# A change to a kernel

A Trainium2 kernel in raw Bass. Each change is traced through the code before it is run; then its result is given, and at the end why.

## The inputs

The reference program's inputs, by name, type and shape:

~~~text
x: float32 [16, 512, 256]
adj: float32 [16, 512, 512]
L0_gnn_W1: float32 [256, 256]
L0_gnn_b1: float32 [256]
L0_gnn_W2: float32 [256, 256]
L0_gnn_b2: float32 [256]
L0_gnn_W3: float32 [256, 256]
L0_gnn_b3: float32 [256]
L1_gnn_Wq: float32 [256, 256]
L1_gnn_bq: float32 [256]
L1_gnn_Wk: float32 [256, 256]
L1_gnn_bk: float32 [256]
L1_gnn_Wv: float32 [256, 256]
L1_gnn_bv: float32 [256]
L1_gnn_Wo: float32 [256, 256]
L1_gnn_bo: float32 [256]
~~~

## The kernel

This version passes the check below. Parts that the changes do not touch are left out, as marked.

~~~python
from contextlib import ExitStack
import numpy as np
import concourse.bass as bass
from concourse import mybir
F32 = mybir.dt.float32
F32R = mybir.dt.float32r
ALU = mybir.AluOpType
ACT = mybir.ActivationFunctionType
P = 128
HEADS = 8
EPS = 1e-5
ADJ_T, AX, H1, S2, H2, S3, OUT3, X_T, K0, Q0, V, K1, Q1 = 0, 4, 6, 8, 10, 12, 14, 18, 20, 21, 22, 24, 25
JOBS = 26
JOB_BANKS = 3
BANK = [(j + (j >= X_T)) % JOB_BANKS for j in range(JOBS)]
PARTS = [2 if j in (AX, AX + 1, H2, H2 + 1) else 1 for j in range(JOBS)]
PLAN = {
    0: [(0, 0), (1, 0)], 1: [(2, 0), (3, 0)],
    2: [(AX, 0)], 3: [(AX, 1)], 5: [(AX + 1, 0)], 6: [(AX + 1, 1)],
    7: [(H1, 0)], 8: [(H1 + 1, 0)],
    10: [(S2, 0)], 11: [(S2 + 1, 0)],
    12: [(H2, 0)], 14: [(H2, 1)], 15: [(H2 + 1, 0)], 16: [(H2 + 1, 1)],
    18: [(S3, 0)], 19: [(S3 + 1, 0)],
    20: [(OUT3, 0)], 21: [(OUT3 + 1, 0)], 22: [(OUT3 + 2, 0)], 23: [(OUT3 + 3, 0)],
    25: [(X_T, 0), (X_T + 1, 0)],
    26: [(K0, 0)], 27: [(Q0, 0)], 28: [(V, 0)], 29: [(V + 1, 0)], 30: [(K1, 0)], 31: [(Q1, 0)],
}
assert [x for i in sorted(PLAN) for x in PLAN[i]] == [(j, k) for j in range(JOBS) for k in range(PARTS[j])]
RELU_JOBS = (H1, H1 + 1, H2, H2 + 1)
VECTOR_ONLY = (*range(OUT3, X_T), V, V + 1)
SCALAR_JOBS = [j for j in range(JOBS) if j not in VECTOR_ONLY]
EXP_LAG, TRANSPOSE_LAG = 1, 4
RINV_LAG, PV_LAG, CTX_LAG, WO_LAG, Y2_LAG, STATS2_LAG, NORM2_LAG = 6, 9, 9, 10, 11, 11, 12
NORM1_LAG = 1
SPLIT_X_SLOTS, LO_OF_X_SLOTS = (9, 13), (11, 14, 17, 18)
RESIDUAL_SLOTS, X_WITH_BIAS_SLOTS = (6, 10, 12, 15), (25, 26, 27, 29)
DRAIN_SLOTS = NORM2_LAG - 3
def gcn_attention_kernel(nc, x, adj, W1, b1, W2, b2, W3, b3, Wq, bq, Wk, bk, Wv, bv, Wo, bo, out):
    B, N, F = x.shape
    NT, FC = N // P, F // P
    DH = F // HEADS
    GROUP = P // DH
    GROUPS = HEADS // GROUP
    SLOTS = HEADS * NT
    STEPS = SLOTS // GROUP
    TERMS = P // DH
    assert (NT, FC, DH, GROUP, GROUPS, TERMS) == (4, 2, 32, 4, 2, 4)
    SCORE_SCALE = 2.0 * DH ** -0.5
    STACK_DMAS = 2 * TERMS
    MASKED = 4
    ACT_COPIES = 3
# ... lines 52 to 54 left out
    with ExitStack() as ctx:
        def sb(name, shape, dt=F32):
            return ctx.enter_context(nc.sbuf_tensor(name, shape, dt))
        def sem(name):
            return ctx.enter_context(nc.semaphore(name))
        ident = sb("ident", [P, P])
# ... lines 61 to 83 left out
        w_gcn = [sb(f"w_gcn_{k}", [P, 3, FC, F], F32R) for k in "hl"]
        w_qkv = [sb(f"w_qkv_{k}", [P, 3, FC, F], F32R) for k in "hl"]
        w_o = sb("w_o", [P, FC, F])
        b_cols = sb("b_cols", [P, 4, FC])
        b_rows = sb("b_rows", [P, 3, F])
# ... lines 89 to 101 left out
        minus_half = sb("minus_half", [P, 2])
        staged = probsT[:, :, :, :].rearrange("p a h n -> p (a h n)")[:, 0:7 * FC * F]\
            .rearrange("p (w c f) -> p w c f", w=7, c=FC)
        b_staged = masked[0:2 * FC, :, 0:P]
        b_by_feature = masked[0:2 * FC, 0, P:2 * P]
        def ps(name):
            return ctx.enter_context(nc.psum_tensor(name, [P, N], F32))
        score_ps = [ps("score0"), ps("score1")]
        turn_ps = [ps("turn0"), ps("turn1")]
        ctx_ps = ps("ctx_ps")
        ctx_acc, rinv_ps, wo_ps = ctx_ps[:, 0:P], ctx_ps[:, P:2 * P], ctx_ps[:, 2 * P:2 * P + F]
        job_ps = [ps(f"job{k}") for k in range(JOB_BANKS)]
        w_loaded = sem("w_loaded")
        ident_zero, ident_ready = sem("ident_zero"), sem("ident_ready")
        b_ordered = sem("b_ordered")
        w_turned, w_hi, w_ready = sem("w_turned"), sem("w_hi"), sem("w_ready")
        x_loaded, adj_loaded = sem("x_loaded"), sem("adj_loaded")
        mask_loaded = [sem(f"mask_loaded{t}") for t in range(NT)]
        stack_ready = [sem(f"stack_ready{g}") for g in range(GROUPS)]
        v_ready = [sem(f"v_ready{g}") for g in range(GROUPS)]
        out_stored = [sem(f"out_stored{k}") for k in range(2)]
        x_hi, x_lo, xb_ready, res_ready = sem("x_hi"), sem("x_lo"), sem("xb_ready"), sem("res_ready")
        job_made, job_hi, job_done = sem("job_made"), sem("job_hi"), sem("job_done")
        hid_hi = sem("hid_hi")
        stats1_ready, mv1_ready = sem("stats1_ready"), sem("mv1_ready")
        ve1_ready, rstd1_ready, xn_ready = sem("ve1_ready"), sem("rstd1_ready"), sem("xn_ready")
        scores_made, masked_ready, shift_ready = sem("scores_made"), sem("masked_ready"), sem("shift_ready")
        probs_ready, turned = sem("probs_ready"), sem("turned")
        copied_act, copied_dve = sem("copied_act"), sem("copied_dve")
        rinv_raw, rinv_ready, pv_made, rinvT_ready, ctx_ready = (
            sem("rinv_raw"), sem("rinv_ready"), sem("pv_made"), sem("rinvT_ready"), sem("ctx_ready"))
        wo_made, y2_ready, stats2_ready, mv2_ready = (
            sem("wo_made"), sem("y2_ready"), sem("stats2_ready"), sem("mv2_ready"))
        ve2_ready, rstd2_ready, out_ready = sem("ve2_ready"), sem("rstd2_ready"), sem("out_ready")
        def exists(graph):
            b, off = graph
            return not isinstance(b, int) or 0 <= b + off < B
        def due(graph, per_graph, count):
            b, off = graph
            n = b * per_graph + (off * per_graph + count)
            return None if isinstance(n, int) and n <= 0 else n
        def held(eng, value):
            return eng.to_reg(value) if value is not None and not isinstance(value, int) else value
        def ago(b, slot, lag):
            return ((b, 0), slot - lag) if slot >= lag else ((b, -1), slot - lag + SLOTS)
        def iterations(eng, iteration, last_looped):
            iteration(-1)
            iteration(0)
            with eng.Fori(1, last_looped + 1) as b:
                iteration(b)
            for b in range(last_looped + 1, B):
                iteration(b)
            iteration(B)
        def slots(b):
            return range(DRAIN_SLOTS if isinstance(b, int) and b == B else SLOTS)
        def jobs_in(slot):
            return [j for j, part in PLAN.get(slot, []) if part == PARTS[j] - 1]
        def last_in_bank(j):
            return max(k if k < j else k - JOBS for k in range(JOBS) if k != j and BANK[k] == BANK[j])
        def scalar_count(j):
            return sum(k <= j for k in SCALAR_JOBS)
        def act_copies(slot):
            return ACT_COPIES * (slot // GROUP) + min(slot % GROUP, ACT_COPIES)
        def split_target(j):
            if j < AX:
                return [t[:, j, :] for t in adjT]
            if j < H1:
                return [t[:, (j - AX) * N:(j - AX + 1) * N] for t in prod]
            if S2 <= j < H2:
                return [t[:, (j - S2) * N:(j - S2 + 1) * N] for t in prod]
            if S3 <= j < OUT3:
                return [t[:, (j - S3) * N:(j - S3 + 1) * N] for t in prod]
            if X_T <= j < K0:
                return [t[:, j - X_T, :] for t in hids]
            raise ValueError(j)
        block = ctx.enter_context(nc.Block())
        @block.sync
        def _(sp):
            for n, w in enumerate((W1, W2, W3, Wq, Wk, Wv, Wo)):
                sp.dma_start(staged[:, n, :, :], w.rearrange("(c p) f -> p c f", p=P)).then_inc(w_loaded, 16)
            sp.dma_start(x_in[:], x_v[0]).then_inc(x_loaded, 16)
            sp.dma_start(adj_in[:], adj_v[0]).then_inc(adj_loaded, 16)
            for n, v in enumerate((b1, b2, bq, bk)):
                sp.dma_start(b_staged[FC * (n % 2):FC * (n % 2 + 1), n // 2, :], v.rearrange("(c p) -> c p", p=P)).then_inc(w_loaded, 16)
            for n, v in enumerate((b3, bv, bo)):
                sp.dma_start(b_rows[:, n, :], v.partition_broadcast(P)).then_inc(w_loaded, 16)
            def load_adj(b):
                if exists((b, 2)):
                    n = held(sp, due((b, 1), JOBS, ADJ_T + NT))
                    sp.wait_ge(ident_ready, 1)
                    sp.wait_ge(job_made, n)
                    sp.dma_start(adj_in[:], adj_v[b + 2]).then_inc(adj_loaded, 16)
            def load_x(b):
                if exists((b, 3)):
                    for used in (x_lo, xb_ready):
                        n = held(sp, due((b, 2), NT, NT))
                        sp.wait_ge(ident_ready, 1)
                        sp.wait_ge(used, n)
                    sp.dma_start(x_in[:], x_v[b + 3]).then_inc(x_loaded, 16)
            def load_mask(b, t):
                if exists((b, 1)):
                    if (n := held(sp, due((b, 0), SLOTS, SLOTS - (NT - 1 - t) * GROUP))) is not None:
                        sp.wait_ge(ident_ready, 1)
                        sp.wait_ge(masked_ready, n)
                    sp.dma_start(mask[:, t, :], adj_v[b + 1, :, t, :]).then_inc(mask_loaded[t], 16)
            def stack_group(b, g, t):
                if exists((b, 1)):
                    n = held(sp, due((b, 1), JOBS, {"k": (K0, K1), "q": (Q0, Q1)}[t][g] + 1))
                    sp.wait_ge(ident_ready, 1)
                    sp.wait_ge(job_done, n)
                    if (n := held(sp, due((b, 0), SLOTS, SLOTS // GROUPS * (g + 1)))) is not None:
                        sp.wait_ge(ident_ready, 1)
                        sp.wait_ge(scores_made, n)
                    for term in range(TERMS):
# ... lines 216 to 219 left out
            def copy_v(b, g):
                if exists((b, 1)):
                    n = held(sp, due((b, 1), JOBS, V + 2))
                    sp.wait_ge(ident_ready, 1)
                    sp.wait_ge(job_done, n)
                    if (n := held(sp, due((b, 0), STEPS, NT * (g + 1)))) is not None:
                        sp.wait_ge(ident_ready, 1)
                        sp.wait_ge(pv_made, n)
                    cols = slice(g * P, (g + 1) * P)
                    sp.dma_start(v_use[:, :, cols], v_new[:, :, cols]).then_inc(v_ready[g], 16)
            def store(graph, t):
                if exists(graph):
                    b, off = graph
                    n = held(sp, due(graph, NT, t + 1))
                    sp.wait_ge(ident_ready, 1)
                    sp.wait_ge(out_ready, n)
                    sp.dma_start(out_v[b + off, :, t, :], out_sb[:, t % 2, :]).then_inc(out_stored[t % 2], 16)
            def iteration(b):
                load_mask_of_previous = not isinstance(b, int) or b >= 0
                if load_mask_of_previous:
                    stack_group(b - 1, 1, "k")
                    store((b, -1), 1)
                    stack_group(b - 1, 1, "q")
                    load_mask(b - 1, NT - 1)
                    store((b, -1), 2)
                load_adj(b)
                if load_mask_of_previous:
                    copy_v(b - 1, 1)
                    store((b, -1), 3)
                if isinstance(b, int) and b == B:
                    return
                load_mask(b, 0)
                load_mask(b, 1)
                stack_group(b, 0, "k")
                stack_group(b, 0, "q")
                load_mask(b, 2)
                store((b, 0), 0)
                copy_v(b, 0)
                load_x(b)
            load_x(-2)
            iterations(sp, iteration, B - 4)
            for k in range(2):
                n = held(sp, due((B - 1, 0), 16 * NT // 2, 16 * NT // 2))
                sp.wait_ge(ident_ready, 1)
                sp.wait_ge(out_stored[k], n)
        @block.tensor
        def _(pe):
            def three(dst, lhs, rhs, chunks, part=0, parts=1, sources=None):
                for c in range(chunks // parts * part, chunks // parts * (part + 1)):
                    if sources is not None:
                        graph, of_chunk = sources
                        pe.wait_ge(job_done, due(graph, JOBS, of_chunk[c] + 1))
                    for i, j in ((0, 0), (0, 1), (1, 0)):
                        last = pe.matmul(dst, lhs(i, c), rhs(j, c), start=(c == 0 and i + j == 0),
                                         stop=(c == chunks - 1 and i == 1))
                return last
            axT_part = [t[:].rearrange("p (c n) -> p c n", c=FC) for t in prod]
            sup_part = [t[:].rearrange("p (t f) -> p t f", t=NT) for t in prod]
            pe.wait_ge(w_loaded, 16 * 14)
            pe.wait_ge(ident_ready, 1)
            for n, bank in enumerate((*job_ps, score_ps[0])):
                for e in range(FC):
                    for c in range(FC):
                        last = pe.transpose(bank[:, (FC * e + c) * P:(FC * e + c + 1) * P],
                                            staged[:, 3 + n, c, e * P:(e + 1) * P], ident[:])
                last.then_inc(w_turned, 1)
            pe.transpose(score_ps[1][:, 0:2 * FC], b_staged[:, 0, :], ident[0:2 * FC, 0:2 * FC])
            pe.wait_ge(b_ordered, 1)
            pe.transpose(score_ps[1][:, 2 * FC:4 * FC], b_by_feature,
                         ident[0:2 * FC, 0:2 * FC]).then_inc(w_turned, 1)
            def job(b, j, part):
                graph = (b, 1)
                if not exists(graph):
                    return
                bank = job_ps[BANK[j]]
                if part == 0 and (n := due(graph, JOBS, last_in_bank(j) + 1)) is not None:
                    pe.wait_ge(job_done, n)
                if j == ADJ_T:
                    pe.wait_ge(adj_loaded, due(graph, 16, 16))
                by_chunk = {AX: (0, 1, 2, 3), H1: (AX, AX + 1), S2: (H1, H1 + 1), H2: (S2, S2, S2 + 1, S2 + 1),
                            S3: (H2, H2 + 1), OUT3: (S3, S3, S3 + 1, S3 + 1), K0: (X_T, X_T + 1)}.get(j)
                sources = None if by_chunk is None else (graph, by_chunk)
                if j < AX:
                    for t in range(NT):
                        last = pe.transpose(bank[:, t * P:(t + 1) * P],
                                            adj_in[:, t, j * P:(j + 1) * P], ident[:])
                elif j < H1:
                    if j == AX and part == 0:
                        pe.wait_ge(x_hi, due(graph, 2, 2))
                        pe.wait_ge(x_lo, due(graph, NT, NT))
                    f = j - AX
                    last = three(bank[:], lambda i, m: xs[i][:, m, f * P:(f + 1) * P],
                                 lambda i, m: adjT[i][:, m, :], NT, part, PARTS[j], sources)
                elif j < S2:
                    f = j - H1
                    last = three(bank[:], lambda i, c: w_gcn[i][:, 0, c, f * P:(f + 1) * P],
                                 lambda i, c: axT_part[i][:, c, :], FC, sources=sources)
                elif j < H2 or S3 <= j < OUT3:
# ... lines 318 to 349 left out
                if part == PARTS[j] - 1:
                    last.then_inc(job_made, 1)
            def scores(b, i):
                graph = (b, 0)
                if not exists(graph):
                    return
                step, h = divmod(i, GROUP)
                g, t = divmod(step, NT)
                if i % (SLOTS // GROUPS) == 0:
                    pe.wait_ge(stack_ready[g], due(graph, 16 * STACK_DMAS, 16 * STACK_DMAS))
                if (n := due(graph, SLOTS, i - 1)) is not None:
                    pe.wait_ge(masked_ready, n)
                head = GROUP * g + h
                pe.matmul(score_ps[i % 2][:], stack["q"][:, head, t * P:(t + 1) * P],
                          stack["k"][:, head, :], start=True, stop=True).then_inc(scores_made, 1)
            def turn(b, i):
                graph, k = ago(b, i, TRANSPOSE_LAG)
                if not exists(graph):
                    return
                pe.wait_ge(probs_ready, due(graph, SLOTS, k + 1))
                if (k - 2) % GROUP < ACT_COPIES:
                    if (n := due(graph, ACT_COPIES * STEPS, act_copies(k - 1))) is not None:
                        pe.wait_ge(copied_act, n)
                else:
                    if (n := due(graph, STEPS, (k - 1) // GROUP)) is not None:
                        pe.wait_ge(copied_dve, n)
                for c in range(NT):
                    last = pe.transpose(turn_ps[k % 2][:, c * P:(c + 1) * P],
                                        probs[:, k % 4, c * P:(c + 1) * P], ident[:])
                last.then_inc(turned, 1)
            def context(b, i):
                if (i - PV_LAG) % GROUP:
                    return
                graph, k = ago(b, i, PV_LAG)
                if not exists(graph):
                    return
                step = k // GROUP
                g, t = divmod(step, NT)
                pe.wait_ge(copied_act, due(graph, ACT_COPIES * STEPS, ACT_COPIES * (step + 1)))
                pe.wait_ge(copied_dve, due(graph, STEPS, step + 1))
                if t == 0:
                    pe.wait_ge(v_ready[g], due(graph, 16, 16))
                if (n := due(graph, STEPS, step)) is not None:
                    pe.wait_ge(ctx_ready, n)
                if (n := due(graph, NT, max(step - NT, 0))) is not None:
                    pe.wait_ge(y2_ready, n)
                for c in range(NT):
                    for h in range(GROUP):
                        col = g * P + DH * h
                        pe.matmul(ctx_acc[DH * h:DH * (h + 1), :], v_use[:, c, col:col + DH],
                                  probsT[:, step % 2, h, c * P:(c + 1) * P],
                                  start=(c == 0), stop=(c == NT - 1), tile_position=(0, DH * h))
                pe.wait_ge(rinv_ready, due(graph, STEPS, step + 1))
                pe.transpose(rinv_ps, rinv_wide[:], ident[:]).then_inc(pv_made, 1)
            def out_product(b, i):
                if (i - WO_LAG) % GROUP:
                    return
                graph, k = ago(b, i, WO_LAG)
                step = k // GROUP
                g, t = divmod(step, NT)
                if not exists(graph) or g != GROUPS - 1:
                    return
                pe.wait_ge(ctx_ready, due(graph, STEPS, step + 1))
                for e in range(FC):
                    last = pe.matmul(wo_ps, ctxT[:, e, t, :], w_o[:, e, :], start=(e == 0), stop=(e == FC - 1))
                last.then_inc(wo_made, 1)
            def iteration(b):
                for i in slots(b):
                    scores(b, i)
                    turn(b, i)
                    context(b, i)
                    out_first = K0 in jobs_in(i)
                    if out_first:
                        out_product(b, i)
                    for j, part in PLAN.get(i, []):
                        job(b, j, part)
                    if not out_first:
                        out_product(b, i)
            pe.wait_ge(w_ready, 9)
            iterations(pe, iteration, B - 2)
        @block.scalar
        def _(act):
            def copy_turned(b, i):
                graph, k = ago(b, i, TRANSPOSE_LAG)
                step, h = divmod(k, GROUP)
                if not exists(graph) or h >= ACT_COPIES:
                    return
                act.wait_ge(turned, due(graph, SLOTS, k + 1))
                if (n := due(graph, STEPS, step - 1)) is not None:
                    act.wait_ge(pv_made, n)
                act.activation(probsT[:, step % 2, h, :], turn_ps[k % 2][:], ACT.Copy).then_inc(copied_act, 1)
            def exponentials(b, i):
                graph, k = ago(b, i, EXP_LAG)
                if not exists(graph):
                    return
                step, h = divmod(k, GROUP)
                act.wait_ge(shift_ready, due(graph, SLOTS, k + 1))
                if (n := due(graph, SLOTS, k - 3)) is not None:
                    act.wait_ge(turned, n)
                if h == 0 and (n := due(graph, STEPS, step - 1)) is not None:
                    act.wait_ge(rinv_raw, n)
                act.activation(probs[:, k % 4, :], masked[:, k % MASKED, :], ACT.Exp, bias=shift[:, h:h + 1],
                               scale=SCORE_SCALE, accum_out=rowsum[:, step % 2, h:h + 1]).then_inc(probs_ready, 1)
            def job(b, j):
                graph = (b, 1)
                if not exists(graph) or j in VECTOR_ONLY:
                    return
                bank = job_ps[BANK[j]][:]
                act.wait_ge(job_made, due(graph, JOBS, j + 1))
                if j in RELU_JOBS:
                    layer, f = (0, j - H1) if j < S2 else (1, j - H2)
                    if (n := due(graph, JOBS, S2 if layer else H2 + 2 - JOBS)) is not None:
                        act.wait_ge(job_done, n)
                    act.activation(hid[:, f, :], bank, ACT.Relu, bias=b_cols[:, layer, f:f + 1]).then_inc(job_hi, 1)
                elif j in (K0, Q0, K1, Q1):
                    g = 0 if j < V else 1
                    t = "q" if j in (Q0, Q1) else "k"
                    if (n := due(graph, 16 * STACK_DMAS, 0)) is not None:
                        act.wait_ge(stack_ready[g], n)
                    act.activation(qk[t][0][:, g, :], bank, ACT.Identity,
                                   bias=b_cols[:, 2 + (t == "k"), g:g + 1]).then_inc(job_hi, 1)
                else:
                    act.activation(split_target(j)[0], bank, ACT.Copy).then_inc(job_hi, 1)
            def split_x(b, k):
                graph = (b, 2)
                if exists(graph):
                    act.wait_ge(x_loaded, due(graph, 16, 16))
                    if (n := due((b, 1), JOBS, AX + 2)) is not None:
                        act.wait_ge(job_made, n)
                    half = slice(2 * k, 2 * k + 2)
                    act.activation(xs[0][:, half, :], x_in[:, half, :], ACT.Copy).then_inc(x_hi, 1)
            def iteration(b):
                for i in slots(b):
                    copy_turned(b, i)
                    exponentials(b, i)
                    if i in SPLIT_X_SLOTS:
                        split_x(b, SPLIT_X_SLOTS.index(i))
                    for j in jobs_in(i):
                        job(b, j)
            for k in range(2):
                split_x(-2, k)
            act.wait_ge(w_ready, 9)
            iterations(act, iteration, B - 3)
        @block.vector
        def _(dve):
            dve.wait_ge(w_loaded, 16 * 14)
            dve.tensor_copy(b_by_feature.rearrange("n (d h) -> n d h", h=GROUP),
                            b_staged[:, 1, :].rearrange("n (h d) -> n d h", h=GROUP)).then_inc(b_ordered, 1)
            dve.tensor_copy(w_gcn[0][:], staged[:, 0:3, :, :]).then_inc(w_hi, 1)
            dve.wait_ge(w_hi, 1)
            dve.tensor_tensor(w_gcn[1][:], staged[:, 0:3, :, :], w_gcn[0][:].bitcast(F32),
                              ALU.subtract).then_inc(w_ready, 1)
            for n, bank in enumerate((*job_ps, score_ps[0])):
                turned_w = bank[:].rearrange("p (e f) -> p e f", e=FC)
                dve.wait_ge(w_turned, n + 1)
                for e in range(FC if n < 3 else 0):
                    split = "(g h d) -> g d h" if n < 2 else "(g h d) -> g h d"
                    hi, lo = (w_qkv[i][:, n, e, :].rearrange("p (g a b) -> p g a b", g=GROUPS,
                                                             a=DH if n < 2 else GROUP) for i in range(2))
                    src = turned_w[:, e, :].rearrange(f"p {split}".replace("-> ", "-> p "), g=GROUPS, h=GROUP)
                    dve.tensor_copy(hi, src).then_inc(w_hi, 1)
                    dve.wait_ge(w_hi, FC * n + e + 2)
                    dve.tensor_tensor(lo, src, hi.bitcast(F32), ALU.subtract).then_inc(w_ready, 1)
                if n == 3:
                    dve.tensor_copy(w_o[:], turned_w).then_inc(w_ready, 1)
            dve.wait_ge(w_turned, 5)
            dve.tensor_copy(b_cols[:].rearrange("p n c -> p (n c)"), score_ps[1][:, 0:4 * FC]).then_inc(w_ready, 1)
            def mask_scores(b, i):
                graph = (b, 0)
                if not exists(graph):
                    return
                t = i // GROUP % NT
                made = held(dve, due(graph, SLOTS, i + 1))
                used = held(dve, due(graph, SLOTS, i + 1 - MASKED))
                loaded = held(dve, due(graph, 16, 16))
                dve.wait_ge(ident_ready, 1)
                dve.wait_ge(scores_made, made)
                if used is not None:
                    dve.wait_ge(probs_ready, used)
                if i % GROUP == 0 and i < SLOTS // GROUPS:
                    dve.wait_ge(mask_loaded[t], loaded)
                dve.tensor_tensor_reduce(masked[:, i % MASKED, :], score_ps[i % 2][:], mask[:, t, :], 1.0,
                                         float(np.finfo(np.float32).min), ALU.mult, ALU.max,
                                         rowmax[:, i % GROUP:i % GROUP + 1]).then_inc(masked_ready, 1)
            def copy_turned(b, i):
                graph, k = ago(b, i, TRANSPOSE_LAG)
                step, h = divmod(k, GROUP)
                if not exists(graph) or h < ACT_COPIES:
                    return
                dve.wait_ge(turned, due(graph, SLOTS, k + 1))
                if (n := due(graph, STEPS, step - 1)) is not None:
                    dve.wait_ge(pv_made, n)
                dve.tensor_copy(probsT[:, step % 2, h, :], turn_ps[k % 2][:]).then_inc(copied_dve, 1)
            def reciprocals(b, i):
                if (i - RINV_LAG) % GROUP:
                    return
                graph, k = ago(b, i, RINV_LAG)
                if not exists(graph):
                    return
                step = k // GROUP
                dve.wait_ge(probs_ready, due(graph, SLOTS, GROUP * (step + 1)))
                dve.reciprocal(rinv[:, step % 2, :], rowsum[:, step % 2, :]).then_inc(rinv_raw, 1)
# ... lines 552 to 564 left out
            def copy_reciprocals(b, i):
                if (i - CTX_LAG) % GROUP:
                    return
                graph, k = ago(b, i, CTX_LAG)
                if not exists(graph):
                    return
                step = k // GROUP
                g, t = divmod(step, NT)
                dve.wait_ge(pv_made, due(graph, STEPS, step + 1))
                dve.tensor_copy(rinvT[:], rinv_ps).then_inc(rinvT_ready, 1)
            def normalise_context(b, i):
                if (i - CTX_LAG) % GROUP:
                    return
                graph, k = ago(b, i, CTX_LAG)
                if not exists(graph):
                    return
                step = k // GROUP
                g, t = divmod(step, NT)
                dve.wait_ge(rinvT_ready, due(graph, STEPS, step + 1))
                dve.tensor_tensor(ctxT[:, g, t, :], ctx_acc, rinvT[:], ALU.mult).then_inc(ctx_ready, 1)
            def residual2(b, i):
                if (i - Y2_LAG) % GROUP:
                    return
                graph, k = ago(b, i, Y2_LAG)
                g, t = divmod(k // GROUP, NT)
                if not exists(graph) or g != GROUPS - 1:
                    return
                dve.wait_ge(wo_made, due(graph, NT, t + 1))
                dve.wait_ge(res_ready, due(graph, NT, NT))
                dve.tensor_tensor(y2[:, t % 2, :], wo_ps, res[:, t, :], ALU.add).then_inc(y2_ready, 1)
            def moments2(b, i):
                if (i - STATS2_LAG) % GROUP:
                    return
                graph, k = ago(b, i, STATS2_LAG)
                g, t = divmod(k // GROUP, NT)
                if not exists(graph) or g != GROUPS - 1:
                    return
                dve.wait_ge(y2_ready, due(graph, NT, t + 1))
                dve.bn_stats(stats2[:, t % 2, :], y2[:, t % 2, :]).then_inc(stats2_ready, 1)
            def variance2(b, i):
                if (i - STATS2_LAG) % GROUP:
                    return
                graph, k = ago(b, i, STATS2_LAG)
                g, t = divmod(k // GROUP, NT)
                if not exists(graph) or g != GROUPS - 1:
                    return
                n = held(dve, due(graph, NT, t + 1))
                dve.wait_ge(ident_ready, 1)
                dve.wait_ge(stats2_ready, n)
                dve.bn_aggr(mv2[:, t % 2, :], stats2[:, t % 2, :]).then_inc(mv2_ready, 1)
            def normalise2(b, i):
                if (i - NORM2_LAG) % GROUP:
                    return
                graph, k = ago(b, i, NORM2_LAG)
                g, t = divmod(k // GROUP, NT)
                if not exists(graph) or g != GROUPS - 1:
                    return
                dve.wait_ge(rstd2_ready, due(graph, NT, t + 1))
                if (n := due(graph, 16 * NT // 2, 16 * (t // 2))) is not None:
                    dve.wait_ge(out_stored[t % 2], n)
                dve.tensor_scalar(out_sb[:, t % 2, :], y2[:, t % 2, :], mv2[:, t % 2, 0:1], rstd2[:, t % 2, 0:1],
                                  ALU.subtract, ALU.mult).then_inc(out_ready, 1)
            def job(b, j):
                graph = (b, 1)
                if not exists(graph):
                    return
                bank = job_ps[BANK[j]][:]
                if j in VECTOR_ONLY:
                    dve.wait_ge(job_made, due(graph, JOBS, j + 1))
                else:
                    dve.wait_ge(job_hi, due(graph, len(SCALAR_JOBS), scalar_count(j)))
                if j in RELU_JOBS:
                    f = j - (H1 if j < S2 else H2)
                    order = (H1, H1 + 1, H2, H2 + 1).index(j)
                    dve.tensor_copy(hids[0][:, f, :], hid[:, f, :]).then_inc(hid_hi, 1)
                    dve.wait_ge(hid_hi, due(graph, len(RELU_JOBS), order + 1))
                    dve.tensor_tensor(hids[1][:, f, :], hid[:, f, :], hids[0][:, f, :].bitcast(F32),
                                      ALU.subtract).then_inc(job_done, 1)
                elif j in (K0, Q0, K1, Q1):
                    g = 0 if j < V else 1
                    t = "q" if j in (Q0, Q1) else "k"
                    dve.scalar_tensor_tensor(out=qk[t][1][:, g, :], in0=bank,
                                             scalar=b_cols[:, 2 + (t == "k"), g:g + 1],
                                             in1=qk[t][0][:, g, :].bitcast(F32),
                                             op0=ALU.add, op1=ALU.subtract).then_inc(job_done, 1)
                elif j in (V, V + 1):
                    for g in range(GROUPS):
                        if (n := due(graph, 16, 0)) is not None:
                            dve.wait_ge(v_ready[g], n)
                    n = 2 * (j - V)
                    dve.tensor_tensor(v_new[:, n:n + 2, :], bank.rearrange("p (t f) -> p t f", t=2),
                                      b_rows[:, 1:2, :].to_broadcast([P, 2, F]), ALU.add).then_inc(job_done, 1)
                else:
                    hi, lo = split_target(j)
                    dve.tensor_tensor(lo, bank, hi.bitcast(F32), ALU.subtract).then_inc(job_done, 1)
            def residual1(b, t):
                graph = (b, 1)
                if not exists(graph):
                    return
                a, k = divmod(t, 2)
                dve.wait_ge(job_made, due(graph, JOBS, OUT3 + t + 1))
                dve.wait_ge(xb_ready, due(graph, NT, t + 1))
                dve.tensor_tensor(y1[:, a, k, :], job_ps[BANK[OUT3 + t]][:, 0:F], xb[:, t, :],
                                  ALU.add).then_inc(job_done, 1)
            def moments1(b, t):
                graph = (b, 1)
                if not exists(graph):
                    return
                a, k = divmod(t, 2)
                dve.wait_ge(job_done, due(graph, JOBS, OUT3 + t + 1))
                dve.bn_stats(stats1[:, a, k, :], y1[:, a, k, :]).then_inc(stats1_ready, 1)
            def variance1(b, t):
                graph = (b, 1)
                if not exists(graph):
                    return
                a, k = divmod(t, 2)
                n = held(dve, due(graph, NT, t + 1))
                dve.wait_ge(ident_ready, 1)
                dve.wait_ge(stats1_ready, n)
                dve.bn_aggr(mv1[:, a, k, :], stats1[:, a, k, :]).then_inc(mv1_ready, 1)
            def normalise1(b, a):
                graph = (b, 1)
                if not exists(graph):
                    return
                dve.wait_ge(rstd1_ready, due(graph, 2, a + 1))
                if (n := due(graph, NT, 0)) is not None:
                    dve.wait_ge(res_ready, n)
                for t in range(2):
                    dve.tensor_scalar(xn[:, 2 * a + t, :], y1[:, a, t, :], mv1[:, a, t, 0:1],
                                      rstd1[:, a, t:t + 1], ALU.subtract, ALU.mult).then_inc(xn_ready, 1)
            def iteration(b):
                for i in slots(b):
                    outs = [j - OUT3 for j in jobs_in(i) if OUT3 <= j < X_T]
                    mask_scores(b, i)
                    if OUT3 + 3 in jobs_in(i - NORM1_LAG):
                        for a in range(2):
                            normalise1(b, a)
                    reciprocals(b, i)
                    copy_reciprocals(b, i)
                    copy_turned(b, i)
                    for t in outs:
                        residual1(b, t)
                    widen_reciprocals(b, i)
                    normalise_context(b, i)
                    for t in outs:
                        moments1(b, t)
                    residual2(b, i)
                    for j in jobs_in(i):
                        if not OUT3 <= j < X_T:
                            job(b, j)
                    moments2(b, i)
                    for t in outs:
                        variance1(b, t)
                    normalise2(b, i)
                    variance2(b, i)
            iterations(dve, iteration, B - 2)
        @block.gpsimd
        def _(pool):
            pool.memset(ident[:], 0.0).then_inc(ident_zero, 1)
            pool.memset(minus_half[:], -0.5).then_inc(ident_zero, 1)
            pool.wait_ge(ident_zero, 2)
            pool.affine_select(out=ident[:], in_=ident[:], compare_op=ALU.not_equal, fill=1.0, base=0,
                               pattern=[[-1, P]], channel_multiplier=1).then_inc(ident_ready, 1)
            def shifts(b, i):
                graph = (b, 0)
                if exists(graph):
                    h = i % GROUP
                    n = held(pool, due(graph, SLOTS, i + 1))
                    pool.wait_ge(ident_ready, 1)
                    pool.wait_ge(masked_ready, n)
                    pool.tensor_scalar(shift[:, h:h + 1], rowmax[:, h:h + 1], -SCORE_SCALE, None,
                                       ALU.mult).then_inc(shift_ready, 1)
            def lo_of_x(b, t):
                graph = (b, 2)
                if exists(graph):
                    pool.wait_ge(x_hi, due(graph, 2, t // 2 + 1))
                    pool.tensor_tensor(xs[1][:, t, :], x_in[:, t, :], xs[0][:, t, :].bitcast(F32),
                                       ALU.subtract).then_inc(x_lo, 1)
            def x_with_bias(b, t):
                graph = (b, 2)
                if exists(graph):
                    if (n := due((b, 1), JOBS, X_T)) is not None:
                        pool.wait_ge(job_done, n)
                    pool.tensor_tensor(xb[:, t, :], x_in[:, t, :], b_rows[:, 0, :], ALU.add).then_inc(xb_ready, 1)
            def residual(b, t):
                graph = (b, 0)
                if exists(graph):
                    pool.wait_ge(xn_ready, due(graph, NT, NT))
                    if (n := due(graph, NT, 0)) is not None:
                        pool.wait_ge(y2_ready, n)
                    pool.tensor_tensor(res[:, t, :], xn[:, t, :], b_rows[:, 2, :], ALU.add).then_inc(res_ready, 1)
            def rstd_1(b, a):
                graph = (b, 1)
                if exists(graph):
                    n = held(pool, due(graph, NT, 2 * a + 2))
                    pool.wait_ge(ident_ready, 1)
                    pool.wait_ge(mv1_ready, n)
                    pool.tensor_scalar(ve1[:, a, :], mv1[:, a, :, 1], EPS, None, ALU.add).then_inc(ve1_ready, 1)
                    pool.wait_ge(ve1_ready, due(graph, 2, a + 1))
                    pool.tensor_tensor(rstd1[:, a, :], ve1[:, a, :], minus_half[:], ALU.pow).then_inc(rstd1_ready, 1)
            def rstd_2(b, i):
                if (i - STATS2_LAG) % GROUP:
# ... lines 767 to 771 left out
                n = held(pool, due(graph, NT, t + 1))
                pool.wait_ge(ident_ready, 1)
                pool.wait_ge(mv2_ready, n)
                pool.tensor_scalar(ve2[:, t % 2, :], mv2[:, t % 2, 1:2], EPS, None, ALU.add).then_inc(ve2_ready, 1)
                pool.wait_ge(ve2_ready, due(graph, NT, t + 1))
                pool.tensor_tensor(rstd2[:, t % 2, :], ve2[:, t % 2, :], minus_half[:, 0:1],
                                   ALU.pow).then_inc(rstd2_ready, 1)
            def iteration(b):
                for i in slots(b):
                    shifts(b, i)
                    rstd_2(b, i)
                    if i in LO_OF_X_SLOTS:
                        lo_of_x(b, LO_OF_X_SLOTS.index(i))
                    if i in X_WITH_BIAS_SLOTS:
                        x_with_bias(b, X_WITH_BIAS_SLOTS.index(i))
                    if i in RESIDUAL_SLOTS:
                        residual(b, RESIDUAL_SLOTS.index(i))
                    for a in range(2):
                        if OUT3 + 2 * a + 1 in jobs_in(i):
                            rstd_1(b, a)
            pool.wait_ge(w_loaded, 16 * 14)
            for t in range(NT):
                lo_of_x(-2, t)
            for t in range(NT):
                x_with_bias(-2, t)
            iterations(pool, iteration, B - 3)
_INS = ["x", "adj", "L0_gnn_W1", "L0_gnn_b1", "L0_gnn_W2", "L0_gnn_b2", "L0_gnn_W3", "L0_gnn_b3",
        "L1_gnn_Wq", "L1_gnn_bq", "L1_gnn_Wk", "L1_gnn_bk", "L1_gnn_Wv", "L1_gnn_bv", "L1_gnn_Wo", "L1_gnn_bo"]
def kernel(**inputs):
    import concourse.bacc as _bacc
    from concourse.bass_utils import run_bass_kernel_spmd as _run
    nc = _bacc.Bacc("TRN2", target_bir_lowering=False, num_devices=1)
    arrays, args = {}, []
    for name in _INS:
        a = np.ascontiguousarray(inputs[name])
        arrays[f"in_{name}"] = a
        args.append(nc.dram_tensor(f"in_{name}", a.shape, mybir.dt.from_np(a.dtype), kind="ExternalInput").ap())
    out = nc.dram_tensor("out", inputs["x"].shape, F32, kind="ExternalOutput").ap()
# ... lines 810 to 813 left out
~~~

## The check

Each version is built for the chip and then run in the instruction-level simulator with its race detector on. The run must end, and the outputs must be finite and agree with the reference within bounds. A version can fail by a data race, a semaphore race, a deadlock, NaN or inf, wrong values, a read of memory that it has not written, or a refusal by the build. The simulator fills memory that was never written with NaN and refuses most reads of bytes that still belong to an earlier tile.

## Change 1, to the kernel above

~~~diff
--- before.py
+++ after.py
@@ -34,6 +34,8 @@
 NORM1_LAG = 1
 SPLIT_X_SLOTS, LO_OF_X_SLOTS = (9, 13), (11, 14, 17, 18)
 RESIDUAL_SLOTS, X_WITH_BIAS_SLOTS = (6, 10, 12, 15), (25, 26, 27, 29)
+QKVO = ((1, 7, 12), (0, 10, 15), (2, 25, 26), (3, 25, 27))
+GCN_SLOT, BIAS_SLOT = 1, 3
 DRAIN_SLOTS = NORM2_LAG - 3
 def gcn_attention_kernel(nc, x, adj, W1, b1, W2, b2, W3, b3, Wq, bq, Wk, bk, Wv, bv, Wo, bo, out):
     B, N, F = x.shape
@@ -111,9 +113,11 @@
         ctx_ps = ps("ctx_ps")
         ctx_acc, rinv_ps, wo_ps = ctx_ps[:, 0:P], ctx_ps[:, P:2 * P], ctx_ps[:, 2 * P:2 * P + F]
         job_ps = [ps(f"job{k}") for k in range(JOB_BANKS)]
-        w_loaded = sem("w_loaded")
+        w_ps, b_ps = (score_ps[0], turn_ps[0], turn_ps[1], ctx_ps), score_ps[1]
+        gcn_loaded, b_loaded, w_loaded = sem("gcn_loaded"), sem("b_loaded"), sem("w_loaded")
         ident_zero, ident_ready = sem("ident_zero"), sem("ident_ready")
-        b_ordered = sem("b_ordered")
+        gcn_hi, gcn_ready = sem("gcn_hi"), sem("gcn_ready")
+        b_ordered, b_turned, b_ready = sem("b_ordered"), sem("b_turned"), sem("b_ready")
         w_turned, w_hi, w_ready = sem("w_turned"), sem("w_hi"), sem("w_ready")
         x_loaded, adj_loaded = sem("x_loaded"), sem("adj_loaded")
         mask_loaded = [sem(f"mask_loaded{t}") for t in range(NT)]
@@ -152,6 +156,8 @@
             for b in range(last_looped + 1, B):
                 iteration(b)
             iteration(B)
+        def starting(b):
+            return isinstance(b, int) and b == -1
         def slots(b):
             return range(DRAIN_SLOTS if isinstance(b, int) and b == B else SLOTS)
         def jobs_in(slot):
@@ -177,14 +183,16 @@
         block = ctx.enter_context(nc.Block())
         @block.sync
         def _(sp):
-            for n, w in enumerate((W1, W2, W3, Wq, Wk, Wv, Wo)):
-                sp.dma_start(staged[:, n, :, :], w.rearrange("(c p) f -> p c f", p=P)).then_inc(w_loaded, 16)
             sp.dma_start(x_in[:], x_v[0]).then_inc(x_loaded, 16)
             sp.dma_start(adj_in[:], adj_v[0]).then_inc(adj_loaded, 16)
+            for n, w in enumerate((W1, W2, W3)):
+                sp.dma_start(staged[:, n, :, :], w.rearrange("(c p) f -> p c f", p=P)).then_inc(gcn_loaded, 16)
             for n, v in enumerate((b1, b2, bq, bk)):
-                sp.dma_start(b_staged[FC * (n % 2):FC * (n % 2 + 1), n // 2, :], v.rearrange("(c p) -> c p", p=P)).then_inc(w_loaded, 16)
+                sp.dma_start(b_staged[FC * (n % 2):FC * (n % 2 + 1), n // 2, :], v.rearrange("(c p) -> c p", p=P)).then_inc(b_loaded, 16)
             for n, v in enumerate((b3, bv, bo)):
-                sp.dma_start(b_rows[:, n, :], v.partition_broadcast(P)).then_inc(w_loaded, 16)
+                sp.dma_start(b_rows[:, n, :], v.partition_broadcast(P)).then_inc(b_loaded, 16)
+            for n, w in enumerate((Wq, Wk, Wv, Wo)):
+                sp.dma_start(staged[:, 3 + n, :, :], w.rearrange("(c p) f -> p c f", p=P)).then_inc(w_loaded, 16)
             def load_adj(b):
                 if exists((b, 2)):
                     n = held(sp, due((b, 1), JOBS, ADJ_T + NT))
@@ -275,18 +283,19 @@
                 return last
             axT_part = [t[:].rearrange("p (c n) -> p c n", c=FC) for t in prod]
             sup_part = [t[:].rearrange("p (t f) -> p t f", t=NT) for t in prod]
-            pe.wait_ge(w_loaded, 16 * 14)
-            pe.wait_ge(ident_ready, 1)
-            for n, bank in enumerate((*job_ps, score_ps[0])):
+            def turn_weights(n, w):
+                pe.wait_ge(w_loaded, 16 * 4)
                 for e in range(FC):
                     for c in range(FC):
-                        last = pe.transpose(bank[:, (FC * e + c) * P:(FC * e + c + 1) * P],
-                                            staged[:, 3 + n, c, e * P:(e + 1) * P], ident[:])
+                        last = pe.transpose(w_ps[n][:, (FC * e + c) * P:(FC * e + c + 1) * P],
+                                            staged[:, 3 + w, c, e * P:(e + 1) * P], ident[:])
                 last.then_inc(w_turned, 1)
-            pe.transpose(score_ps[1][:, 0:2 * FC], b_staged[:, 0, :], ident[0:2 * FC, 0:2 * FC])
-            pe.wait_ge(b_ordered, 1)
-            pe.transpose(score_ps[1][:, 2 * FC:4 * FC], b_by_feature,
-                         ident[0:2 * FC, 0:2 * FC]).then_inc(w_turned, 1)
+            def turn_biases():
+                pe.wait_ge(b_loaded, 16 * 7)
+                pe.transpose(b_ps[:, 0:2 * FC], b_staged[:, 0, :], ident[0:2 * FC, 0:2 * FC])
+                pe.wait_ge(b_ordered, 1)
+                pe.transpose(b_ps[:, 2 * FC:4 * FC], b_by_feature,
+                             ident[0:2 * FC, 0:2 * FC]).then_inc(b_turned, 1)
             def job(b, j, part):
                 graph = (b, 1)
                 if not exists(graph):
@@ -296,6 +305,13 @@
                     pe.wait_ge(job_done, n)
                 if j == ADJ_T:
                     pe.wait_ge(adj_loaded, due(graph, 16, 16))
+                if starting(b):
+                    for layer, first in enumerate((H1, S2, S3)):
+                        if j == first:
+                            pe.wait_ge(gcn_ready, layer + 1)
+                    for n, first in enumerate((K0, Q0, V)):
+                        if j == first:
+                            pe.wait_ge(w_ready, FC * (n + 1))
                 by_chunk = {AX: (0, 1, 2, 3), H1: (AX, AX + 1), S2: (H1, H1 + 1), H2: (S2, S2, S2 + 1, S2 + 1),
                             S3: (H2, H2 + 1), OUT3: (S3, S3, S3 + 1, S3 + 1), K0: (X_T, X_T + 1)}.get(j)
                 sources = None if by_chunk is None else (graph, by_chunk)
@@ -410,11 +426,19 @@
                 if not exists(graph) or g != GROUPS - 1:
                     return
                 pe.wait_ge(ctx_ready, due(graph, STEPS, step + 1))
+                if isinstance(b, int) and b == 0:
+                    pe.wait_ge(w_ready, 3 * FC + 1)
                 for e in range(FC):
                     last = pe.matmul(wo_ps, ctxT[:, e, t, :], w_o[:, e, :], start=(e == 0), stop=(e == FC - 1))
                 last.then_inc(wo_made, 1)
             def iteration(b):
                 for i in slots(b):
+                    if starting(b):
+                        for n, (w, turn_slot, _) in enumerate(QKVO):
+                            if i == turn_slot:
+                                turn_weights(n, w)
+                        if i == BIAS_SLOT:
+                            turn_biases()
                     scores(b, i)
                     turn(b, i)
                     context(b, i)
@@ -425,7 +449,7 @@
                         job(b, j, part)
                     if not out_first:
                         out_product(b, i)
-            pe.wait_ge(w_ready, 9)
+            pe.wait_ge(ident_ready, 1)
             iterations(pe, iteration, B - 2)
         @block.scalar
         def _(act):
@@ -456,6 +480,8 @@
                     return
                 bank = job_ps[BANK[j]][:]
                 act.wait_ge(job_made, due(graph, JOBS, j + 1))
+                if starting(b) and j == H1:
+                    act.wait_ge(b_ready, 1)
                 if j in RELU_JOBS:
                     layer, f = (0, j - H1) if j < S2 else (1, j - H2)
                     if (n := due(graph, JOBS, S2 if layer else H2 + 2 - JOBS)) is not None:
@@ -486,34 +512,36 @@
                         split_x(b, SPLIT_X_SLOTS.index(i))
                     for j in jobs_in(i):
                         job(b, j)
+                    if starting(b) and i == GCN_SLOT:
+                        act.wait_ge(gcn_loaded, 16 * 3)
+                        for layer in range(3):
+                            act.activation(w_gcn[0][:, layer, :, :], staged[:, layer, :, :],
+                                           ACT.Copy).then_inc(gcn_hi, 1)
             for k in range(2):
                 split_x(-2, k)
-            act.wait_ge(w_ready, 9)
             iterations(act, iteration, B - 3)
         @block.vector
         def _(dve):
-            dve.wait_ge(w_loaded, 16 * 14)
-            dve.tensor_copy(b_by_feature.rearrange("n (d h) -> n d h", h=GROUP),
-                            b_staged[:, 1, :].rearrange("n (h d) -> n d h", h=GROUP)).then_inc(b_ordered, 1)
-            dve.tensor_copy(w_gcn[0][:], staged[:, 0:3, :, :]).then_inc(w_hi, 1)
-            dve.wait_ge(w_hi, 1)
-            dve.tensor_tensor(w_gcn[1][:], staged[:, 0:3, :, :], w_gcn[0][:].bitcast(F32),
-                              ALU.subtract).then_inc(w_ready, 1)
-            for n, bank in enumerate((*job_ps, score_ps[0])):
-                turned_w = bank[:].rearrange("p (e f) -> p e f", e=FC)
+            def split_weights(n, w):
+                turned_w = w_ps[n][:].rearrange("p (e f) -> p e f", e=FC)
                 dve.wait_ge(w_turned, n + 1)
-                for e in range(FC if n < 3 else 0):
-                    split = "(g h d) -> g d h" if n < 2 else "(g h d) -> g h d"
-                    hi, lo = (w_qkv[i][:, n, e, :].rearrange("p (g a b) -> p g a b", g=GROUPS,
-                                                             a=DH if n < 2 else GROUP) for i in range(2))
-                    src = turned_w[:, e, :].rearrange(f"p {split}".replace("-> ", "-> p "), g=GROUPS, h=GROUP)
+                if w == 3:
+                    dve.tensor_copy(w_o[:], turned_w).then_inc(w_ready, 1)
+                    return
+                for e in range(FC):
+                    order = "p (g h d) -> p g d h" if w < 2 else "p (g h d) -> p g h d"
+                    hi, lo = (w_qkv[i][:, w, e, :].rearrange("p (g a b) -> p g a b", g=GROUPS,
+                                                             a=DH if w < 2 else GROUP) for i in range(2))
+                    src = turned_w[:, e, :].rearrange(order, g=GROUPS, h=GROUP)
                     dve.tensor_copy(hi, src).then_inc(w_hi, 1)
-                    dve.wait_ge(w_hi, FC * n + e + 2)
+                    dve.wait_ge(w_hi, FC * n + e + 1)
                     dve.tensor_tensor(lo, src, hi.bitcast(F32), ALU.subtract).then_inc(w_ready, 1)
-                if n == 3:
-                    dve.tensor_copy(w_o[:], turned_w).then_inc(w_ready, 1)
-            dve.wait_ge(w_turned, 5)
-            dve.tensor_copy(b_cols[:].rearrange("p n c -> p (n c)"), score_ps[1][:, 0:4 * FC]).then_inc(w_ready, 1)
+            def order_biases():
+                dve.wait_ge(b_loaded, 16 * 7)
+                dve.tensor_copy(b_by_feature.rearrange("n (d h) -> n d h", h=GROUP),
+                                b_staged[:, 1, :].rearrange("n (h d) -> n d h", h=GROUP)).then_inc(b_ordered, 1)
+                dve.wait_ge(b_turned, 1)
+                dve.tensor_copy(b_cols[:].rearrange("p n c -> p (n c)"), b_ps[:, 0:4 * FC]).then_inc(b_ready, 1)
             def mask_scores(b, i):
                 graph = (b, 0)
                 if not exists(graph):
@@ -717,6 +745,12 @@
                         variance1(b, t)
                     normalise2(b, i)
                     variance2(b, i)
+                    if starting(b):
+                        for n, (w, _, split_slot) in enumerate(QKVO):
+                            if i == split_slot:
+                                split_weights(n, w)
+                        if i == BIAS_SLOT:
+                            order_biases()
             iterations(dve, iteration, B - 2)
         @block.gpsimd
         def _(pool):
@@ -789,9 +823,13 @@
                     for a in range(2):
                         if OUT3 + 2 * a + 1 in jobs_in(i):
                             rstd_1(b, a)
-            pool.wait_ge(w_loaded, 16 * 14)
             for t in range(NT):
                 lo_of_x(-2, t)
+            for layer in range(3):
+                pool.wait_ge(gcn_hi, layer + 1)
+                pool.tensor_tensor(w_gcn[1][:, layer, :, :], staged[:, layer, :, :],
+                                   w_gcn[0][:, layer, :, :].bitcast(F32), ALU.subtract).then_inc(gcn_ready, 1)
+            pool.wait_ge(b_loaded, 16 * 7)
             for t in range(NT):
                 x_with_bias(-2, t)
             iterations(pool, iteration, B - 3)
~~~

### Trace

1. The hunks, in order.
- Constants: QKVO rows (w, turn slot, split slot), GCN_SLOT 1, BIAS_SLOT 3.
- Banks and semaphores: `w_ps` = score0, turn0, turn1, ctx_ps; `b_ps` = score1. `w_loaded` is split into gcn_loaded, b_loaded and w_loaded; gcn_hi, gcn_ready, b_turned and b_ready are new.
- `starting(b)`: true only for the Python integer -1.
- SP: x and adj first, then three GCN weights, seven biases, four weights.
- PE: `turn_weights`, `turn_biases`, called in `iteration`; waits in `job` and `out_product`; the opening wait is now ident_ready.
- ACT: b_ready before H1; three hi copies of w_gcn at slot 1; the w_ready wait goes.
- DVE: the prologue becomes `split_weights` and `order_biases`, called at the end of a slot.
- Pool: lo halves of w_gcn before the loop; a b_loaded wait before x_with_bias.

2. DMA counts. gcn_loaded receives 3 x 16 = 48 and ACT waits 48. b_loaded receives 4 + 3 = 7 DMAs, 112, and PE, DVE and Pool wait 112. w_loaded receives 64 and PE waits 64. Each wait asks for the full total, which matches the Trainium skill's DMA page: only the full increments mean that the data has landed. These close.

3. Is the weight order consistent? QKVO gives w = 1, 0, 2, 3: Wk, Wq, Wv, Wo. PE reads `staged[:, 3 + w, ...]` and DVE writes `w_qkv[i][:, w, ...]`, the same index as before. w_hi after each hi copy reaches FC*n+e+1 = 1, 2, 3, 4, 5, 6, as waited. w_ready reaches 2 after K, 4 after Q, 6 after V, 7 after Wo. K0 waits 2, Q0 4, V 6, and out_product waits 3*2+1 = 7. The counts agree.

4. Do the new banks meet a user in iteration -1? scores, turn, context and mask_scores all test graph (-1, 0), and `exists` gives false. In iteration 0, scores(0,0) writes score0 after stack_ready[0], which SP increments after waiting for job_done of K0 and Q0; DVE raises those in slots 26 and 27, behind the slot 12 split. turn0, turn1 and ctx_ps are written later, behind masks that DVE issues after the slot 27 copy. Closed by DVE order and those waits.

5. Do the staging aliases survive? staged lies in probsT (3584 of its floats) and b_staged in masked. probsT is first written by copy_turned in iteration 0, after `turned`; PE's own staged reads precede that, and Pool's reads end in gcn_ready 3, which PE waits for at S3. masked is rewritten by DVE in iteration 0, after its own b_turned wait. Ordered.

6. GCN path. ACT at the end of slot 1 waits gcn_loaded 48, copies three layers and increments gcn_hi 1 to 3. Pool, after lo_of_x(-2), waits 1, 2, 3 and writes w_gcn[1], incrementing gcn_ready. PE's H1 (slot 7) waits 1, S2 waits 2, S3 waits 3. AX needs x_lo 4, which Pool issues before any gcn_hi wait, so no circle there. Pool operands are in SBUF, which is legal.

7. Bias path: who increments b_ordered, and when? PE at iteration -1, slot 3 runs this first in the slot:
`if i == BIAS_SLOT: turn_biases()`
and inside it, after b_loaded 112 and one transpose, `pe.wait_ge(b_ordered, 1)`. Only afterwards in that slot comes `for j, part in PLAN.get(i, []): job(b, j, part)`. PLAN[3] is [(AX, 1)], so the job that raises job_made to 5 stands behind that wait.

8. DVE by hand, iteration -1. Slot 0 does jobs 0 and 1; slot 1 does 2 and 3. PE makes these in its slots 0 and 1. ACT copies them, raising job_hi to 4, and DVE raises job_done to 4. Slot 2: jobs_in(2) is empty, since (AX, 0) is not the last of PARTS[4] = 2. Slot 3: jobs_in(3) = [4]. The DVE body runs `for j in jobs_in(i): ... job(b, j)` before the added tail `if i == BIAS_SLOT: order_biases()`. So DVE first meets `dve.wait_ge(job_hi, due(graph, len(SCALAR_JOBS), scalar_count(j)))`. With graph (-1, 1) this is scalar_count(4) = 5.

9. Who gives job_hi 5? Only ACT's job(-1, 4), whose first line is `act.wait_ge(job_made, due(graph, JOBS, j + 1))`, that is job_made >= 5. job_made is 4 after the transposes. The fifth comes from PE's `if part == PARTS[j] - 1: last.then_inc(job_made, 1)` for (AX, 1), still behind the b_ordered wait.

10. Can anything break the circle? b_ordered has one increment, the tensor_copy in order_biases, which is behind DVE's job_hi 5. PE waits b_ordered 1, ACT waits job_made 5, DVE waits job_hi 5. Each wait is in the engine's own instruction stream, and matmuls keep program order by the Trainium skill's TensorE page; only LDWEIGHTS is pulled ahead. The AX matmuls cannot pass the wait. The old code had the copy as DVE's first work, with no job before it. This is a circular wait independent of timing.

11. Remaining places. The other turns do not repeat it: K is turned by PE at slot 7 and split by DVE at 12; V and Wo are turned at 25 and split at 26 and 27. PE never waits on a split before the DVE slot that performs it can be reached: K0 at slot 26 needs the slots 12 split, and V at 28 needs slot 26. ACT's b_ready wait at H1 (slot 7) would be met if slot 3 finished. The left-out lines of `job` cover the branches from S2/H2 on and do not touch AX; those of the other functions come after or lie outside this circle.

12. Forecast. No race or unwritten read was found before slot 3 of iteration -1. There PE, DVE and ACT wait on each other for ever, on every schedule, with AX never completing. The first failure expected is a deadlock.

Verdict before the run: it deadlocks (chance of passing: 3 in 100).

### Result

The version deadlocked.

~~~text
DeadlockException: Deadlock detected!
simulate(): machine quiescent with 58 timeline(s) still parked — deadlock:
  core 0 I-2988: parked on SemWait { wait: SyncWait { sync_type: semaphore, id: 129, ant_name: Some("job_made"), wait_mode: sem_ge_imm, wait_value: Some(5), wait_reg: None }, receive_overhead_ns: 8 }
  core 0 I-4036: parked on SemWait { wait: SyncWait { sync_type: semaphore, id: 130, ant_name: Some("job_hi"), wait_mode: sem_ge_imm, wait_value: Some(5), wait_reg: None }, receive_overhead_ns: 7 }
[cut]
~~~

## Trying a fix

Steps 7 to 10 found this circle: I-2988 is ACT's wait for job_made 5, I-4036 DVE's for job_hi 5. The message is cut before any b_ordered line. The bias slot must hold no job; slot 4 is empty in PLAN and precedes H1's b_ready wait.

~~~diff
--- before.py
+++ after.py
@@ -36,5 +36,5 @@
 RESIDUAL_SLOTS, X_WITH_BIAS_SLOTS = (6, 10, 12, 15), (25, 26, 27, 29)
 QKVO = ((1, 7, 12), (0, 10, 15), (2, 25, 26), (3, 25, 27))
-GCN_SLOT, BIAS_SLOT = 1, 3
+GCN_SLOT, BIAS_SLOT = 1, 4
 DRAIN_SLOTS = NORM2_LAG - 3
 def gcn_attention_kernel(nc, x, adj, W1, b1, W2, b2, W3, b3, Wq, bq, Wk, bk, Wv, bv, Wo, bo, out):
~~~

PE now issues both AX parts before it waits for b_ordered, so job_made reaches 5, ACT raises job_hi to 5, and DVE finishes slot 3 and reaches order_biases. In slot 4 PE and DVE have only each other to wait for, and b_ready comes before H1 in slot 7. No count or memory use changes. The remaining risk is a race in the rewritten prologue that the deadlock hid; the printed waits appear to order every staging alias and bank. Chance of passing: 90 in 100.

The patched version passed the check.

The pass confirms that slot 4 breaks the circle and that no further fault shows in the simulator; the patched version was not run on a chip. The fault is cured. The bias turn moves one slot later. "The bias slot must hold no job" is too strong: in slot 3, calling `order_biases()` before DVE's jobs would also do by the code. "have only each other to wait for" leaves out b_loaded 112, for which both engines wait.

## Why change 1 failed

The rule comes from the code: each engine's stream meets its waits in order, and here the one increment needed stood behind one of them. In the original kernel DVE made the reordering copy before any job, after w_loaded only, and PE turned the biases before its loop. A chip would hang too, since no timing can supply the increment.

The trace in hindsight. Steps 7 to 10 decided it.

Step 4 is false in "all test graph (-1, 0)": through `ago`, turn and context test (-1, -1) in slots below their lags of 4 and 9. That graph does not exist either, so the conclusion stands.

The other counts hold: 48, 112 and 64 for the loads, w_hi 1 to 6, w_ready 2, 4, 6, 7. The patched version keeps those banks, aliases and QKVO slots and met no fault there in the simulator. Step 11 set aside the left-out lines of `job`; they hold no part of this circle.

To carry over. When one-time setup is moved into a software-pipelined loop, check for each handshake between two engines whether the waiter stands ahead of work that the incrementing engine must see finished, in that slot or in any other, before it reaches its increment.
